# A change to a kernel

A Trainium2 kernel in raw Bass. Each change is traced through the code before it is run; then its result is given, and at the end why.

## The inputs

From the reference program:

~~~python
kernel_name = 'mk_vit_tower_d1_tok_img768_r4_5b4ac8'
~~~

The reference program's inputs, by name, type and shape:

~~~text
x: float32 [64, 3, 224, 224]
L0_tok_W_lin: float32 [192, 768]
L0_tok_b_lin: float32 [192]
L0_tok_cls_token: float32 [1, 192]
L0_attn_Wq: float32 [192, 192]
L0_attn_bq: float32 [192]
L0_attn_Wk: float32 [192, 192]
L0_attn_bk: float32 [192]
L0_attn_Wv: float32 [192, 192]
L0_attn_bv: float32 [192]
L0_ffn_posembed: float32 [16, 192]
L0_ffn_pos_w: float32 [192, 192]
L0_ffn_pos_b: float32 [192]
L0_ffn_gate_w: float32 [192, 192]
L0_ffn_gate_b: float32 [192]
L0_ffn_eg_w: float32 [16, 96, 192]
L0_ffn_eu_w: float32 [16, 96, 192]
L0_ffn_ed_w: float32 [16, 192, 192]
L0_ffn_sg_w: float32 [192, 384]
L0_ffn_su_w: float32 [192, 384]
L0_ffn_sd_w: float32 [384, 192]
L0_ffn_ln_g: float32 [192]
L0_ffn_ln_b: float32 [192]
L0_ffn_m1_w: float32 [192, 192]
L0_ffn_m1_b: float32 [192]
L0_ffn_m2_w: float32 [192, 192]
L0_ffn_m2_b: float32 [192]
~~~

## The kernel

This version passes the check below. Parts that the changes do not touch are left out, as marked.

~~~python
from contextlib import ExitStack
import concourse.bass as bass
from concourse import mybir
ALU = mybir.AluOpType
ACT = mybir.ActivationFunctionType
F32 = mybir.dt.float32
BF16 = mybir.dt.bfloat16
U16 = mybir.dt.uint16
IMAGES, SIDE, PATCH, CHANNELS = 64, 14, 16, 3
TOKENS = SIDE * SIDE + 1
PATCH_DIM = CHANNELS * PATCH * PATCH
PC = PATCH_DIM // 128
D = 192
HALF = D // 2
CHUNK = [99, 98]
E = 16
K = D // 2
SI = 2 * D
ROUNDS = K // 8
ROWS = IMAGES * TOKENS
TILES = -(-ROWS // 128)
PADDED = (TILES + 1) * 128
LO, HI = 16, D // 16
GROUP = 8
GROUPS = 128 // GROUP
WIDE = 512
PARTS = E * K // WIDE
UNITS = GROUPS * PARTS
RING = 3
SHARED = SI // D
BLOCKS = E + SHARED
GATES = E // 2
LOWEST = -3.0e38
SORT_INCS = 2 * 2 * ROUNDS * (E // 2)
PER_STEP = 4
def wait(engine, semaphore, value):
    if isinstance(value, int) and value <= 0:
        return
    engine.wait_ge(semaphore, value)
def phase_a(nc, t, h1_dram, x2_dram):
    with ExitStack() as ctx:
        def sb(name, shape, dt=F32):
            return ctx.enter_context(nc.sbuf_tensor(name, shape, dt))
        def sem(name):
            return ctx.enter_context(nc.semaphore(name))
        n_img = PER_STEP
        wlin = sb("wlin", [128, PC, D])
        base = sb("base", [CHUNK[0], 2, D])
# ... lines 49 to 53 left out
        zeros = sb("zeros", [128, D])
# ... lines 55 to 60 left out
        xn = [sb(f"xn{i}", [CHUNK[0], 2, D]) for i in range(n_img)]
        xnt = [sb(f"xnt{i}", [HALF + 1, 2, TOKENS]) for i in range(n_img)]
        qt = [sb(f"qt{i}", [HALF, 2, TOKENS]) for i in range(n_img)]
        kv = [sb(f"kv{i}", [CHUNK[0], 2, 2 * D]) for i in range(n_img)]
        kvm = [sb(f"kvm{i}", [HALF, 2, D]) for i in range(n_img)]
        h1 = [sb(f"h1_{i}", [CHUNK[0], 2, D]) for i in range(n_img)]
        x2 = [sb(f"x2_{i}", [CHUNK[0], 2, D]) for i in range(n_img)]
        pa = [ctx.enter_context(nc.psum_tensor(f"pa{i}", [128, WIDE], F32)) for i in range(n_img)]
        pb = [ctx.enter_context(nc.psum_tensor(f"pb{i}", [128, WIDE], F32)) for i in range(n_img)]
        s_w = sem("a_weights")
        s_zero = sem("a_zeros")
        s_eps = sem("a_eps")
        s_held = sem("a_vector_waits_passed")
        s_ones = sem("a_ones_row")
        s_in = [sem(f"a_patches_loaded{i}") for i in range(n_img)]
# ... lines 76 to 91 left out
        s_h1 = sem("a_h1")
        s_st2 = sem("a_stats2")
        s_mv2 = sem("a_moments2")
        s_sd2 = sem("a_deviation2")
        s_rs2 = sem("a_reciprocal2")
        s_x2 = sem("a_normed2")
        s_out = sem("a_stored")
        N_W = 6 * 16
        def steps(engine, body):
            body(0)
            with engine.Fori(1, IMAGES // n_img) as it:
                body(it)
        with nc.Block() as block:
            @block.sync
            def _(sp):
                sp.dma_start(wlin[:], t["w_lin"].rearrange("(c p) n -> p c n", p=128)).then_inc(s_w, 16)
                sp.dma_start(base[:], t["base"].rearrange("c p n -> p c n")).then_inc(s_w, 16)
                sp.dma_start(wq[:], t["wq"].rearrange("(c p) n -> p c n", p=HALF)).then_inc(s_w, 16)
                sp.dma_start(bq[:], t["bq"]).then_inc(s_w, 16)
                sp.dma_start(wkv[:], t["wkv"].rearrange("c p n -> p c n")).then_inc(s_w, 16)
                sp.dma_start(ident[:], t["ident"]).then_inc(s_w, 16)
                def body(it):
                    for i in range(n_img):
                        wait(sp, s_emb, n_img * (it - 1) + i + 1)
                        sp.dma_start(patches[i][:], t["patches"][bass.ds(n_img * it + i, 1)]
                                     .rearrange("a p c n -> (a p) c n")).then_inc(s_in[i], 16)
                steps(sp, body)
            @block.gpsimd
            def _(pool):
                nc.gpsimd.memset(zeros[:], 0.0).then_inc(s_zero, 1)
                pool.wait_ge(s_zero, 1)
                for first in range(ROWS, PADDED, 64):
                    for dram in (h1_dram, x2_dram):
                        pool.dma_start(dram[first:first + 64], zeros[0:64, :]).then_inc(s_out, 16)
                def body(it):
                    for i in range(n_img):
                        pool.wait_ge(s_x2, n_img * it + i + 1)
                        row = TOKENS * (n_img * it + i)
                        for c, size in enumerate(CHUNK):
                            first = row + c * CHUNK[0]
                            pool.dma_start(h1_dram[bass.ds(first, size)], h1[i][0:size, c, :]).then_inc(s_out, 16)
                            pool.dma_start(x2_dram[bass.ds(first, size)], x2[i][0:size, c, :]).then_inc(s_out, 16)
                steps(pool, body)
                pool.wait_ge(s_out, 16 * (4 * IMAGES + 2 * (PADDED - ROWS) // 64))
            @block.tensor
            def _(pe):
                pe.wait_ge(s_w, N_W)
                def body(it):
                    def n(i):
                        return n_img * it + i + 1
                    for i in range(n_img):
                        wait(pe, s_qt, n(i) - n_img)
                        wait(pe, s_kv, 2 * (n(i) - n_img))
                        pe.wait_ge(s_in[i], 16 * (it + 1))
                        for c, size in enumerate(CHUNK):
                            for p in range(PC):
# ... lines 148 to 199 left out
            def _(dve):
# ... lines 201 to 204 left out
                dve.wait_ge(s_w, N_W)
                def norm(it, src, dst, s_src, s_stat, s_mom, s_dev, s_rec, s_dst):
                    def n(i):
                        return n_img * it + i + 1
# ... lines 209 to 232 left out
                def body(it):
                    def n(i):
                        return n_img * it + i + 1
                    for i in range(n_img):
                        dve.wait_ge(s_emb, n(i))
                        for c, size in enumerate(CHUNK):
                            op = nc.vector.tensor_tensor(h0[i][0:size, c, :], pa[i][0:size, c * D:(c + 1) * D],
                                                         base[0:size, c, :], ALU.add)
                        op.then_inc(s_h0, 1)
                    norm(it, h0, xn, s_h0, s_st, s_mv, s_sd, s_rs, s_xn)
                    for i in range(n_img):
                        for c, size in enumerate(CHUNK):
                            dve.wait_ge(s_kvp, 2 * (n(i) - 1) + c + 1)
                            nc.vector.tensor_copy(kv[i][0:size, c, :], (pb, pa)[c][i][0:size, 0:2 * D])\
                                .then_inc(s_kv, 1)
                    for i in range(n_img):
                        if i == 0 and not isinstance(it, int):
                            dve.wait_ge(s_out, 16 * (4 * n_img * it + 2 * (PADDED - ROWS) // 64))
                        dve.wait_ge(s_op, n(i))
                        for c, size in enumerate(CHUNK):
                            op = nc.vector.tensor_tensor(h1[i][0:size, c, :], pb[i][0:size, c * D:(c + 1) * D],
                                                         h0[i][0:size, c, :], ALU.add)
                        op.then_inc(s_h1, 1)
                    norm(it, h1, x2, s_h1, s_st2, s_mv2, s_sd2, s_rs2, s_x2)
                steps(dve, body)
            @block.scalar
            def _(act):
                act.wait_ge(s_eps, 1)
                act.wait_ge(s_w, N_W)
                def body(it):
                    def n(i):
                        return n_img * it + i + 1
                    for i in range(n_img):
                        act.wait_ge(s_mv, n(i))
                        for c, size in enumerate(CHUNK):
                            op = nc.scalar.activation(sd[i][0:size, c:c + 1], mv[i][0:size, c, 1:2], ACT.Sqrt,
                                                      bias=eps[0:size, :])
                        op.then_inc(s_sd, 1)
                    for i in range(n_img):
                        act.wait_ge(s_xtp, n(i))
                        nc.scalar.activation(xnt[i][0:HALF, :, :].rearrange("p a b -> p (a b)"),
                                             pb[i][0:HALF, 0:2 * TOKENS], ACT.Copy).then_inc(s_xt, 1)
                    for i in range(n_img):
                        act.wait_ge(s_q, n(i))
                        for e in range(2):
                            op = nc.scalar.activation(qt[i][:, e, :], pa[i][0:HALF, e * TOKENS:(e + 1) * TOKENS],
                                                      ACT.Identity, bias=bq[:, e:e + 1])
                        op.then_inc(s_qt, 1)
                    for i in range(n_img):
                        act.wait_ge(s_mp, n(i))
                        nc.scalar.activation(kvm[i][:].rearrange("p a b -> p (a b)"), pb[i][0:HALF, 0:2 * D],
                                             ACT.Copy, scale=float(D) ** -0.5).then_inc(s_m, 1)
                    for i in range(n_img):
                        act.wait_ge(s_mv2, n(i))
                        for c, size in enumerate(CHUNK):
                            op = nc.scalar.activation(sd[i][0:size, c:c + 1], mv[i][0:size, c, 1:2], ACT.Sqrt,
                                                      bias=eps[0:size, :])
                        op.then_inc(s_sd2, 1)
                steps(act, body)
def phase_b(nc, t, h1_dram, x2_dram, out):
    with ExitStack() as ctx:
        def sb(name, shape, dt=F32):
            return ctx.enter_context(nc.sbuf_tensor(name, shape, dt))
        def sem(name):
            return ctx.enter_context(nc.semaphore(name))
        gatew = sb("gatew", [HALF + 1, 2, E * D])
# ... lines 299 to 304 left out
        m2b = sb("m2b", [1, D])
        cols = sb("cols", [HALF, 6])
        ident = sb("ident_b", [128, 128])
        pick_hi = sb("pick_hi", [128, GROUPS, GROUP * HI], BF16)
        pick_lo = sb("pick_lo", [128, GROUPS, GROUP * LO], BF16)
        gather = sb("gather", [GROUP * LO, 2 * 128 - GROUP])
        own_hi = sb("own_hi", [GROUP * HI, 1])
        own_lo = sb("own_lo", [GROUP * LO, 1])
        ones = sb("ones", [1, 128])
        eps = sb("eps_b", [128, 1])
        xin = sb("xin", [128, D])
        xsh = sb("xsh", [128, D])
        h1t = sb("h1t", [128, D])
        xt = sb("xt", [HALF + 1, 2, 128])
# ... lines 319 to 321 left out
        idx = sb("idx", [128, E, K], U16)
        hi = sb("hi", [128, E * K], BF16)
        lo = sb("lo", [128, E * K], BF16)
        nmax = sb("nmax", [128, E])
        total = sb("total", [128, E])
        rtotal = sb("rtotal", [128, E])
        xbd = sb("xbd", [GROUP * HI, GROUPS, GROUP, LO])
        hi_s = [sb(f"hi_s{r}", [GROUP * HI, WIDE], BF16) for r in range(RING)]
        lo_s = [sb(f"lo_s{r}", [GROUP * LO, WIDE], BF16) for r in range(RING)]
        hot = [sb(f"hot{r}", [GROUP * HI, WIDE]) for r in range(RING)]
        cand = [sb(f"cand{r}", [GROUP * LO, WIDE]) for r in range(RING)]
        kept = [sb(f"kept{r}", [GROUP * LO, WIDE]) for r in range(RING)]
        gwt = [sb(f"gwt{b}", [K, 4, 128]) for b in range(2)]
        silu = [sb(f"silu{b}", [HALF, 2 * 128]) for b in range(2)]
        act_s = [sb(f"act{b}", [HALF, 2 * 128]) for b in range(2)]
        carrier = sb("carrier", [128, 1])
        stats = sb("stats_b", [128, 6])
        mv = sb("mv_b", [128, 2])
# ... lines 340 to 345 left out
        bank = [ctx.enter_context(nc.psum_tensor(f"bank{i}", [128, WIDE], F32)) for i in range(8)]
        acc = bank[0:3]
        p_hi, p_lo, p_cand, p_misc = bank[3], bank[4], bank[5:7], bank[7]
        p_h, p_t, p_y = bank[3:5], bank[5], bank[6]
        s_w = sem("b_weights")
        s_const = sem("b_constants")
        s_held = sem("b_pool_waits_passed")
        s_held_v = sem("b_vector_waits_passed")
        s_pe = sem("b_posembed")
        s_pet = sem("b_posembed_steps")
        s_gw0 = sem("b_gate_weights")
        s_xin = sem("b_x_loaded")
        s_xsh = sem("b_shared_x_loaded")
        s_h1 = sem("b_h1_loaded")
        s_bd = sem("b_block_diagonal_loaded")
# ... lines 361 to 367 left out
        s_nmax = sem("b_negative_max")
        s_exp = sem("b_exponentials")
        s_rt = sem("b_reciprocal_totals")
        s_wt = sem("b_gate_softmax")
        s_hp = sem("b_hi_broadcast")
        s_lp = sem("b_lo_broadcast")
        s_hs = sem("b_hi_copied")
        s_ls = sem("b_lo_copied")
        s_hot = sem("b_one_hot")
        s_mask = sem("b_mask")
        s_cp = sem("b_candidates")
        s_cs = sem("b_candidates_copied")
        s_kept = sem("b_kept")
        s_acc = sem("b_accumulated")
        s_gx = sem("b_gathered_weighted")
# ... lines 383 to 400 left out
        s_o = sem("b_result")
        s_out = sem("b_stored")
        loads = [
            (w_gu[:], t["w_gu"]), (w_dn[:], t["w_dn"]), (ws_gu[:], t["ws_gu"]), (ws_dn[:], t["ws_dn"]),
            (m1[:], t["m1"]), (m2[:], t["m2"]), (m2b[:], t["m2b"]), (cols[:], t["cols"]), (ident[:], t["ident"]),
            (pick_hi[:], t["pick_hi"]), (pick_lo[:], t["pick_lo"]), (gather[:], t["gather"]),
            (own_hi[:], t["own_hi"]), (own_lo[:], t["own_lo"]),
        ]
        N_W = 16 * len(loads)
        def steps(engine, body):
            body(0, 0)
            body(1, 1)
            with engine.Fori(2, TILES - 1, 2) as k:
                body(k, 0)
                body(k + 1, 1)
            body(TILES - 1, 0)
            body(TILES, 1)
        assert TILES % 2 == 1
        with ExitStack() as setup:
# ... lines 420 to 425 left out
            with nc.Block() as block:
                @block.sync
                def _(sp):
                    for dst, src in loads:
                        sp.dma_start(dst, src).then_inc(s_w, 16)
                    sp.dma_start(pos_w, t["pos_w"]).then_inc(s_pe, 16)
                    sp.dma_start(posT[0:HALF, :], t["posT"]).then_inc(s_pe, 16)
                    sp.dma_start(pos_b, t["pos_b"]).then_inc(s_pe, 16)
                    sp.dma_start(raw_w, t["gate_w"]).then_inc(s_pe, 16)
                    for e in range(E):
                        sp.dma_start(gatew[HALF:HALF + 1, 1, e * D:(e + 1) * D], t["gate_b"]).then_inc(s_pe, 16)
                    sp.wait_ge(s_w, N_W)
                @block.gpsimd
                def _(pool):
                    nc.gpsimd.memset(xbd[:], 0.0)
                @block.vector
                def _(dve):
                    nc.vector.memset(eps[:], 1e-6)
                    nc.vector.memset(ones[:], 1.0)
                    nc.vector.memset(xt[HALF:HALF + 1, :, :], 1.0).then_inc(s_const, 1)
                    dve.wait_ge(s_pet, 1)
                    nc.vector.reduce_max(nmax[0:E, 0:1], p_misc[0:E, 0:D], mybir.AxisListType.X).then_inc(s_pet, 1)
                    dve.wait_ge(s_pet, 2)
                    nc.vector.tensor_scalar(nmax[0:E, 1:2], nmax[0:E, 0:1], -1.0, None, ALU.mult).then_inc(s_pet, 1)
                    dve.wait_ge(s_pet, 4)
                    nc.vector.reciprocal(rtotal[0:E, 0:1], total[0:E, 0:1]).then_inc(s_pet, 1)
                    dve.wait_ge(s_pet, 5)
                    nc.vector.tensor_scalar(pe_l, pe_l, rtotal[0:E, 0:1], None, ALU.mult).then_inc(s_pet, 1)
                    dve.wait_ge(s_pet, 7)
                    nc.vector.tensor_copy(pe_t, p_misc[0:HALF, 0:2 * E]).then_inc(s_pet, 1)
                    dve.wait_ge(s_pet, 8)
                    for e in range(E):
                        for f in range(2):
                            op = nc.vector.tensor_scalar(gatew[0:HALF, f, e * D:(e + 1) * D],
                                                         raw_w[:, f * D:(f + 1) * D],
                                                         pe_t[:, f * E + e:f * E + e + 1], None, ALU.mult)
                    op.then_inc(s_gw0, 1)
                @block.scalar
                def _(act):
                    act.wait_ge(s_pet, 3)
                    nc.scalar.activation(pe_l, p_misc[0:E, 0:D], ACT.Exp, bias=nmax[0:E, 1:2],
                                         accum_out=total[0:E, 0:1]).then_inc(s_pet, 1)
                @block.tensor
                def _(pe):
                    pe.wait_ge(s_w, N_W)
                    pe.wait_ge(s_pe, 16 * (4 + E))
                    pe.wait_ge(s_const, 1)
                    for f in range(2):
                        nc.tensor.matmul(p_misc[0:E, 0:D], posT[0:HALF, f * E:(f + 1) * E],
                                         pos_w[:, f * D:(f + 1) * D], start=f == 0, stop=False)
                    nc.tensor.matmul(p_misc[0:E, 0:D], ones[:, 0:E], pos_b, start=False, stop=True)\
                        .then_inc(s_pet, 1)
                    pe.wait_ge(s_pet, 6)
                    for f in range(2):
                        mm = nc.tensor.transpose(p_misc[0:HALF, f * E:(f + 1) * E],
                                                 pe_l[:, f * HALF:(f + 1) * HALF], ident[0:E, 0:E])
                    mm.then_inc(s_pet, 1)
        def is_first(k):
            return isinstance(k, int) and k == 0
        def is_last(k):
            return isinstance(k, int) and k == TILES
        with nc.Block() as block:
            @block.sync
            def _(sp):
                sp.dma_start(xin[:], x2_dram[0:128]).then_inc(s_xin, 16)
                def load_diagonal(tile, k):
                    wait(sp, s_cp, UNITS * (k - 1))
                    rows = x2_dram[bass.ds(128 * tile, 128)].rearrange(
                        "(g t) (h l) -> t h g l", t=GROUP, l=LO)
                    for b in range(GROUP):
                        sp.dma_start(xbd[b * HI:(b + 1) * HI, :, b, :], rows[b]).then_inc(s_bd, 16)
                def body(k, parity):
                    n = k - 1
                    if not is_last(k):
                        sp.wait_ge(s_xtp, k + 1)
                        sp.dma_start(xin[:], x2_dram[bass.ds(128 * (k + 1), 128)] if not is_first(k)
                                     else x2_dram[128:256]).then_inc(s_xin, 16)
                    if not is_first(k):
                        wait(sp, s_xsp, n)
                        sp.dma_start(xsh[:], x2_dram[bass.ds(128 * n, 128)]).then_inc(s_xsh, 16)
                        wait(sp, s_o, n)
                        sp.dma_start(h1t[:], h1_dram[bass.ds(128 * n, 128)]).then_inc(s_h1, 16)
                    if not is_last(k):
                        load_diagonal(k, k + 1)
                    if not is_first(k):
                        sp.wait_ge(s_o, k)
                        sp.dma_start(out[bass.ds(128 * n, 128)], res[:]).then_inc(s_out, 16)
                steps(sp, body)
                sp.wait_ge(s_out, 16 * TILES)
            @block.tensor
            def _(pe):
# ... lines 517 to 535 left out
                def broadcast(k, u):
                    done = UNITS * (k - 1)
                    at = slice((u % PARTS) * WIDE, (u % PARTS + 1) * WIDE)
                    if u == 0:
                        pe.wait_ge(s_cast, 2 * k)
                        wait(pe, s_a, BLOCKS * (k - 1))
                    wait(pe, s_hs, done + u)
                    nc.tensor.matmul(p_hi[0:GROUP * HI, :], pick_hi[:, u // PARTS, :], hi[:, at],
                                     start=True, stop=True).then_inc(s_hp, 1)
                    wait(pe, s_ls, done + u)
                    nc.tensor.matmul(p_lo[:, :], pick_lo[:, u // PARTS, :], lo[:, at],
                                     start=True, stop=True).then_inc(s_lp, 1)
                def candidates(k, u):
                    done = UNITS * (k - 1)
                    if u == 0:
                        pe.wait_ge(s_bd, 16 * GROUP * k)
                    if u < 2:
                        wait(pe, s_yn, k - 1)
                        wait(pe, s_ts, E // 4 * (k - 1))
                    wait(pe, s_cs, done + u - 1)
                    pe.wait_ge(s_hot, done + u + 1)
                    nc.tensor.matmul(p_cand[u % 2][:, :], xbd[:, u // PARTS].rearrange("p a b -> p (a b)"),
                                     hot[u % RING][:], start=True, stop=True).then_inc(s_cp, 1)
                def accumulate(k, u):
                    done = UNITS * (k - 1)
                    grp = u // PARTS
                    if u == 0:
                        wait(pe, s_gx, PARTS * (k - 1))
                    pe.wait_ge(s_kept, done + u + 1)
                    first = 128 - GROUP - GROUP * grp
                    nc.tensor.matmul(acc[u % PARTS][:, :], gather[:, first:first + 128], kept[u % RING][:],
                                     start=grp == 0, stop=grp == GROUPS - 1,
                                     skip_group_check=True).then_inc(s_acc, 1)
                def shared_transposes(k):
                    pe.wait_ge(s_xsh, 16 * k)
# ... lines 571 to 575 left out
                def expert_transposes(k, q):
                    if q == 0:
                        pe.wait_ge(s_gx, PARTS * k)
                    pe.wait_ge(s_cs, UNITS * k)
                    wait(pe, s_ts, E // 4 * (k - 1) + q)
                    for j in range(4):
# ... lines 582 to 584 left out
                def hidden(k, b):
                    if b < 2:
                        pe.wait_ge(s_hs, UNITS * k)
                        pe.wait_ge(s_ls, UNITS * k)
                    wait(pe, s_a, BLOCKS * (k - 1) + b - 1)
                    dst = p_h[b % 2]
# ... lines 591 to 606 left out
                def down(k, b):
                    if b == 0:
                        pe.wait_ge(s_cs, UNITS * k)
                    pe.wait_ge(s_a, BLOCKS * (k - 1) + b + 1)
                    for f in range(2):
# ... lines 612 to 634 left out
                parity_of = [0]
                def body(k, parity):
                    parity_of[0] = parity
                    if not is_last(k):
                        transposes(k)
                    if is_first(k):
                        for q in range(GATES):
                            gates(k, q)
                        return
                    for u in range(-2, UNITS):
                        if u + 2 < UNITS:
                            broadcast(k, u + 2)
                        if 0 <= u + 1 < UNITS:
                            candidates(k, u + 1)
                        if u >= 0:
                            accumulate(k, u)
                        if u % 5 == 2 and u // 5 < GATES and not is_last(k):
                            gates(k, u // 5)
                    shared_transposes(k)
                    for b in range(BLOCKS + 1):
                        if b == SHARED:
                            expert_transposes(k, 0)
                        if b < BLOCKS:
                            hidden(k, b)
                        if b >= 1:
                            down(k, b - 1)
                        if b >= SHARED and (b - SHARED) % 4 == 0 and (b - SHARED) // 4 + 1 < E // 4:
                            expert_transposes(k, (b - SHARED) // 4 + 1)
                    tail(k)
# ... lines 664 to 668 left out
            def _(act):
                def copy_xt(k):
                    act.wait_ge(s_xtp, k + 2)
                    wait(act, s_gp, GATES * (k + 1))
                    nc.scalar.activation(xt[0:HALF].rearrange("p a b -> p (a b)"), p_misc[0:HALF, 0:256],
                                         ACT.Copy).then_inc(s_xt, 1)
                def copy_gates(k, q, parity):
                    act.wait_ge(s_gp, GATES * (k + 1) + q + 1)
                    nc.scalar.activation(g[1 - parity][:, 2 * q:2 * q + 2, :].rearrange("p a b -> p (a b)"),
                                         p_misc[:, 0:2 * D], ACT.Copy).then_inc(s_g, 1)
                def copy_hi(k, u):
                    act.wait_ge(s_hp, UNITS * (k - 1) + u + 1)
                    wait(act, s_hot, UNITS * (k - 1) + u + 1 - RING)
                    nc.scalar.activation(hi_s[u % RING][:], p_hi[0:GROUP * HI, :], ACT.Copy).then_inc(s_hs, 1)
                def copy_lo(k, u):
                    act.wait_ge(s_lp, UNITS * (k - 1) + u + 1)
                    wait(act, s_mask, UNITS * (k - 1) + u + 1 - RING)
                    nc.scalar.activation(lo_s[u % RING][:], p_lo[:, :], ACT.Copy).then_inc(s_ls, 1)
                def copy_candidates(k, u):
                    act.wait_ge(s_cp, UNITS * (k - 1) + u + 1)
                    wait(act, s_kept, UNITS * (k - 1) + u + 1 - RING)
                    nc.scalar.activation(cand[u % RING][:], p_cand[u % 2][:, :], ACT.Copy).then_inc(s_cs, 1)
                def body(k, parity):
                    p = 1 - parity
                    if not is_first(k):
                        act.wait_ge(s_idx, 2 * k)
                        nc.scalar.activation(hi[:], hi[:].bitcast(U16), ACT.Copy).then_inc(s_cast, 1)
                        nc.scalar.activation(lo[:], lo[:].bitcast(U16), ACT.Copy).then_inc(s_cast, 1)
                    if not is_last(k):
                        copy_xt(k)
                    if is_first(k):
                        for q in range(GATES):
                            copy_gates(k, q, parity)
                        return
                    for u in range(-2, UNITS):
                        if u + 2 < UNITS:
                            copy_hi(k, u + 2)
                            copy_lo(k, u + 2)
                        if 0 <= u + 1 < UNITS:
                            copy_candidates(k, u + 1)
                        if u == 3:
                            act.wait_ge(s_nmax, k)
                            for e in range(E):
                                op = nc.scalar.activation(w[p][:, e, :], w[p][:, e, :], ACT.Exp,
                                                          bias=nmax[:, e:e + 1], accum_out=total[:, e:e + 1])
                            op.then_inc(s_exp, 1)
                        if u % 5 == 2 and u // 5 < GATES and not is_last(k):
                            copy_gates(k, u // 5, parity)
                    act.wait_ge(s_xsp, k)
                    nc.scalar.activation(xst[:].rearrange("p a b -> p (a b)"), p_misc[0:HALF, 0:256],
                                         ACT.Copy).then_inc(s_xss, 1)
                    def copy_t(q):
                        act.wait_ge(s_tp, E // 4 * (k - 1) + q + 1)
                        if q >= 2:
                            act.wait_ge(s_h, BLOCKS * (k - 1) + SHARED + 4 * (q - 1))
                        nc.scalar.activation(gwt[q % 2][:].rearrange("p a b -> p (a b)"), p_t[0:K, :],
                                             ACT.Copy).then_inc(s_ts, 1)
                    for b in range(BLOCKS):
                        if b == SHARED:
# ... lines 728 to 733 left out
                    act.wait_ge(s_mv, k)
                    nc.scalar.activation(sd[:], mv[:, 1:2], ACT.Sqrt, bias=eps[:]).then_inc(s_sd, 1)
                    act.wait_ge(s_np, k)
                    for f in range(2):
# ... lines 738 to 748 left out
                steps(act, body)
            @block.gpsimd
            def _(pool):
                def body(k, parity):
                    if is_first(k):
                        return
                    done = UNITS * (k - 1)
                    def mark(u):
                        pool.wait_ge(s_hs, done + u + 1)
                        wait(pool, s_cp, done + u + 1 - RING)
                        pool.sem_inc(s_held, 1)
                        nc.gpsimd.tensor_scalar(hot[u % RING][:], hi_s[u % RING][:], own_hi[:, 0:1], None,
                                                ALU.is_equal).then_inc(s_hot, 1)
                        pool.wait_ge(s_ls, done + u + 1)
                        wait(pool, s_acc, done + u + 1 - RING)
                        pool.sem_inc(s_held, 1)
                        nc.gpsimd.tensor_scalar(kept[u % RING][:], lo_s[u % RING][:], own_lo[:, 0:1], None,
                                                ALU.is_equal).then_inc(s_mask, 1)
                    def keep(u):
                        pool.wait_ge(s_mask, done + u + 1)
                        pool.wait_ge(s_cs, done + u + 1)
                        nc.gpsimd.tensor_tensor(kept[u % RING][:], kept[u % RING][:], cand[u % RING][:],
                                                ALU.mult).then_inc(s_kept, 1)
                    for u in range(UNITS + 1):
                        if u < UNITS:
                            mark(u)
                        if u >= 1:
                            keep(u - 1)
                steps(pool, body)
            @block.vector
            def _(dve):
                def start(k, parity):
                    p = 1 - parity
                    dve.wait_ge(s_sort, SORT_INCS)
                    dve.sem_clear(s_sort)
                    wait(dve, s_lp, UNITS * (k - 1))
                    flat = idx[:].rearrange("p a b -> p (a b)")
                    nc.vector.tensor_scalar(hi[:].bitcast(U16), flat, 4, None,
                                            ALU.logical_shift_right).then_inc(s_idx, 1)
                    nc.vector.tensor_scalar(lo[:].bitcast(U16), flat, LO - 1, None,
                                            ALU.bitwise_and).then_inc(s_idx, 1)
                    nc.vector.tensor_scalar(nmax[:], w[p][:, :, 0], -1.0, None, ALU.mult).then_inc(s_nmax, 1)
                def normalise(k, p):
                    dve.wait_ge(s_exp, k)
# ... lines 793 to 796 left out
                def weigh(k, p, c):
                    if c == 0:
                        dve.wait_ge(s_wt, k)
                        dve.wait_ge(s_acc, UNITS * k)
                    flat = w[p][:].rearrange("p a b -> p (a b)")[:, c * WIDE:(c + 1) * WIDE]
                    nc.vector.tensor_tensor(flat, acc[c][:, :], flat, ALU.mult).then_inc(s_gx, 1)
# ... lines 803 to 807 left out
                def norm_stats(k):
                    dve.wait_ge(s_dn, BLOCKS * k)
                    nc.vector.bn_stats(stats[:], p_y[:, 0:D]).then_inc(s_st, 1)
                def norm_moments(k):
                    dve.wait_ge(s_st, k)
                    dve.sem_inc(s_held_v, 1)
                    nc.vector.bn_aggr(mv[:], stats[:]).then_inc(s_mv, 1)
                def norm_reciprocal(k):
                    dve.wait_ge(s_sd, k)
                    nc.vector.reciprocal(rstd[:], sd[:]).then_inc(s_rs, 1)
# ... lines 818 to 821 left out
                def residual(k):
                    dve.wait_ge(s_h1, 16 * k)
                    wait(dve, s_out, 16 * (k - 1))
                    dve.wait_ge(s_op, k)
                    nc.vector.tensor_tensor(res[:], p_misc[:, 0:D], h1t[:], ALU.add).then_inc(s_o, 1)
                def body(k, parity):
                    p = 1 - parity
                    if not is_first(k):
                        start(k, parity)
                    if not is_last(k):
                        wait(dve, s_tp, E // 4 * (k - 1))
                        dve.wait_ge(s_g, GATES * (k + 1))
                        nc.vector.tensor_copy(carrier[:], eps[:])
                    incs = 0
                    for step in range(ROUNDS * E // 2):
                        pair, r = step // ROUNDS, step % ROUNDS
                        if not is_last(k):
                            feats = [g[parity][:, 2 * pair + i, :] for i in range(2)]
                            tops = [w[parity][:, 2 * pair + i, 8 * r:8 * r + 8] for i in range(2)]
                            for i in range(2):
                                if r:
                                    dve.wait_ge(s_sort, incs - 1)
                                nc.vector.max(tops[i], feats[i]).then_inc(s_sort, 1)
                                incs += 1
                            for i in range(2):
                                dve.wait_ge(s_sort, incs - 1 + i)
                                nc.vector.max_index(idx[:, 2 * pair + i, 8 * r:8 * r + 8], tops[i], feats[i])
                            for i in range(2):
                                nc.vector.match_replace(feats[i], tops[i], feats[i], LOWEST).then_inc(s_sort, 1)
                                incs += 1
                        if is_first(k):
                            continue
                        if step == 8:
                            normalise(k, p)
                        if step == 71:
                            for c in range(PARTS):
                                weigh(k, p, c)
                        if 72 <= step < 72 + BLOCKS:
                            activate(k, step - 72)
                        if step == 91:
                            norm_stats(k)
                            norm_moments(k)
                        if step == 92:
                            norm_reciprocal(k)
                            norm_apply(k)
                        if step == 95:
                            residual(k)
                steps(dve, body)
def build(nc, t, out):
    h1_dram = nc.dram_tensor("h1_scratch", [PADDED, D], F32, kind="Internal").ap()
    x2_dram = nc.dram_tensor("x2_scratch", [PADDED, D], F32, kind="Internal").ap()
    phase_a(nc, t, h1_dram, x2_dram)
    phase_b(nc, t, h1_dram, x2_dram, out)
def kernel(**inputs):
    import ml_dtypes
    import numpy as np
    import concourse.bacc as bacc
    from concourse.bass_utils import run_bass_kernel_spmd
    a = {n.replace("L0_", "").replace("ffn_", "").replace("attn_", ""): np.asarray(v) for n, v in inputs.items()}
    def chunked(m, p=HALF):
        return m.reshape(-1, p, m.shape[-1]).transpose(1, 0, 2)
# ... lines 883 to 896 left out
    t = {
# ... lines 898 to 914 left out
        "m2": chunked(a["m2_w"]),
        "m2b": a["m2_b"][None],
        "cols": np.concatenate([a[n].reshape(2, HALF) for n in ("ln_g", "ln_b", "m1_b")]).T,
        "pick_hi": pick[HI].astype(ml_dtypes.bfloat16),
        "pick_lo": pick[LO].astype(ml_dtypes.bfloat16),
        "gather": gather.astype(np.float32),
        "own_hi": (np.arange(GROUP * HI) % HI).astype(np.float32)[:, None],
        "own_lo": (np.arange(GROUP * LO) % LO).astype(np.float32)[:, None],
    }
    nc = bacc.Bacc("TRN2", target_bir_lowering=False, num_devices=1)
    arrays, aps = {}, {}
    for name, value in t.items():
        value = np.ascontiguousarray(value)
        arrays[f"in_{name}"] = value
        aps[name] = nc.dram_tensor(f"in_{name}", value.shape, mybir.dt.from_np(value.dtype),
                                   kind="ExternalInput").ap()
    out = nc.dram_tensor("out_rows", [TILES * 128, D], F32, kind="ExternalOutput").ap()
# ... lines 932 to 935 left out
~~~

## The check

Each version is built for the chip and then run in the instruction-level simulator with its race detector on. The run must end, and the outputs must be finite and agree with the reference within bounds. A version can fail by a data race, a semaphore race, a deadlock, NaN or inf, wrong values, a read of memory that it has not written, or a refusal by the build. The simulator fills memory that was never written with NaN and refuses most reads of bytes that still belong to an earlier tile. The race detector takes semaphore waits and drains, with what follows from them, as order. Queue order serves between TensorE's matmuls and transposes, except in the row-tile case below; on another engine it does not order a compute instruction's write after an earlier compute instruction's read, whatever the distance. It also counts as data races, when nothing orders them, two engines on one PSUM bank and 32-partition quadrant, reads included; two matmuls from different row tiles of one tiling mode into one bank and quadrant; and two Pool instructions in which different Q7 cores both read or both write the same 16 partitions, the cores being counted from each operand's start partition. A wait on an engine's compute instruction covers its earlier compute instructions. Most reads of SBUF or PSUM bytes last written under another tensor's name are refused, padding included.

## Change 1, to the kernel above

~~~diff
--- before.py
+++ after.py
@@ -33,11 +33,13 @@
 LOWEST = -3.0e38
 SORT_INCS = 2 * 2 * ROUNDS * (E // 2)
 PER_STEP = 4
+STEPS_A = IMAGES // PER_STEP
+SPLIT = 3
 def wait(engine, semaphore, value):
     if isinstance(value, int) and value <= 0:
         return
     engine.wait_ge(semaphore, value)
-def phase_a(nc, t, h1_dram, x2_dram):
+def phase_a(nc, t, h1_dram, x2_dram, parts_dram):
     with ExitStack() as ctx:
         def sb(name, shape, dt=F32):
             return ctx.enter_context(nc.sbuf_tensor(name, shape, dt))
@@ -65,6 +67,8 @@
         kvm = [sb(f"kvm{i}", [HALF, 2, D]) for i in range(n_img)]
         h1 = [sb(f"h1_{i}", [CHUNK[0], 2, D]) for i in range(n_img)]
         x2 = [sb(f"x2_{i}", [CHUNK[0], 2, D]) for i in range(n_img)]
+        parts = [sb(f"parts{i}", [CHUNK[0], SPLIT, 2, D], BF16) for i in range(n_img)]
+        rest = [sb(f"rest{i}", [CHUNK[0], 2, D]) for i in range(n_img)]
         pa = [ctx.enter_context(nc.psum_tensor(f"pa{i}", [128, WIDE], F32)) for i in range(n_img)]
         pb = [ctx.enter_context(nc.psum_tensor(f"pb{i}", [128, WIDE], F32)) for i in range(n_img)]
         s_w = sem("a_weights")
@@ -95,12 +99,15 @@
         s_sd2 = sem("a_deviation2")
         s_rs2 = sem("a_reciprocal2")
         s_x2 = sem("a_normed2")
+        s_part = sem("a_parts")
+        s_pad = sem("a_padding_stored")
         s_out = sem("a_stored")
         N_W = 6 * 16
         def steps(engine, body):
             body(0)
-            with engine.Fori(1, IMAGES // n_img) as it:
+            with engine.Fori(1, STEPS_A - 1) as it:
                 body(it)
+            body(STEPS_A - 1)
         with nc.Block() as block:
             @block.sync
             def _(sp):
@@ -110,29 +117,61 @@
                 sp.dma_start(bq[:], t["bq"]).then_inc(s_w, 16)
                 sp.dma_start(wkv[:], t["wkv"].rearrange("c p n -> p c n")).then_inc(s_w, 16)
                 sp.dma_start(ident[:], t["ident"]).then_inc(s_w, 16)
-                def body(it):
+                def load(it):
                     for i in range(n_img):
                         wait(sp, s_emb, n_img * (it - 1) + i + 1)
                         sp.dma_start(patches[i][:], t["patches"][bass.ds(n_img * it + i, 1)]
                                      .rearrange("a p c n -> (a p) c n")).then_inc(s_in[i], 16)
+                sp.wait_ge(s_zero, 1)
+                for first in range(ROWS, PADDED, 64):
+                    sp.dma_start(h1_dram[first:first + 64], zeros[0:64, :]).then_inc(s_pad, 16)
+                    sp.dma_start(x2_dram[first:first + 64], zeros[0:64, :]).then_inc(s_pad, 16)
+                    for m in range(SPLIT):
+                        sp.dma_start(parts_dram[m, first:first + 64], zeros[0:64, 0:HALF].bitcast(BF16))\
+                            .then_inc(s_pad, 16)
+                sp.wait_ge(s_pad, 16 * (2 + SPLIT) * (PADDED - ROWS) // 64)
+                load(0)
+                def body(it):
+                    if not isinstance(it, int) or it < STEPS_A - 1:
+                        load(it + 1)
+                    for i in range(n_img):
+                        row = TOKENS * (n_img * it + i)
+                        sp.wait_ge(s_part, 4 * (n_img * it + i + 1))
+                        for c, size in enumerate(CHUNK):
+                            rows = bass.ds(row + c * CHUNK[0], size)
+                            sp.dma_start(h1_dram[rows], h1[i][0:size, c, :]).then_inc(s_out, 16)
+                            sp.dma_start(x2_dram[rows], x2[i][0:size, c, :]).then_inc(s_out, 16)
+                            sp.dma_start(parts_dram[:, rows].rearrange("m p n -> p m n"),
+                                         parts[i][0:size, :, c, :]).then_inc(s_out, 16)
                 steps(sp, body)
+                sp.wait_ge(s_out, 16 * 6 * IMAGES)
             @block.gpsimd
             def _(pool):
                 nc.gpsimd.memset(zeros[:], 0.0).then_inc(s_zero, 1)
-                pool.wait_ge(s_zero, 1)
-                for first in range(ROWS, PADDED, 64):
-                    for dram in (h1_dram, x2_dram):
-                        pool.dma_start(dram[first:first + 64], zeros[0:64, :]).then_inc(s_out, 16)
                 def body(it):
                     for i in range(n_img):
                         pool.wait_ge(s_x2, n_img * it + i + 1)
-                        row = TOKENS * (n_img * it + i)
-                        for c, size in enumerate(CHUNK):
-                            first = row + c * CHUNK[0]
-                            pool.dma_start(h1_dram[bass.ds(first, size)], h1[i][0:size, c, :]).then_inc(s_out, 16)
-                            pool.dma_start(x2_dram[bass.ds(first, size)], x2[i][0:size, c, :]).then_inc(s_out, 16)
+                        seen = 4 * (n_img * it + i)
+                        for c, size in enumerate(CHUNK):
+                            op = nc.gpsimd.tensor_tensor(parts[i][0:size, 0, c, :], x2[i][0:size, c, :],
+                                                         zeros[0:size, :], ALU.add)
+                        op.then_inc(s_part, 1)
+                        pool.wait_ge(s_part, seen + 1)
+                        for c, size in enumerate(CHUNK):
+                            op = nc.gpsimd.tensor_tensor(rest[i][0:size, c, :], x2[i][0:size, c, :],
+                                                         parts[i][0:size, 0, c, :], ALU.subtract)
+                        op.then_inc(s_part, 1)
+                        pool.wait_ge(s_part, seen + 2)
+                        for c, size in enumerate(CHUNK):
+                            op = nc.gpsimd.tensor_tensor(parts[i][0:size, 1, c, :], rest[i][0:size, c, :],
+                                                         zeros[0:size, :], ALU.add)
+                        op.then_inc(s_part, 1)
+                        pool.wait_ge(s_part, seen + 3)
+                        for c, size in enumerate(CHUNK):
+                            op = nc.gpsimd.tensor_tensor(parts[i][0:size, 2, c, :], rest[i][0:size, c, :],
+                                                         parts[i][0:size, 1, c, :], ALU.subtract)
+                        op.then_inc(s_part, 1)
                 steps(pool, body)
-                pool.wait_ge(s_out, 16 * (4 * IMAGES + 2 * (PADDED - ROWS) // 64))
             @block.tensor
             def _(pe):
                 pe.wait_ge(s_w, N_W)
@@ -246,8 +285,8 @@
                             nc.vector.tensor_copy(kv[i][0:size, c, :], (pb, pa)[c][i][0:size, 0:2 * D])\
                                 .then_inc(s_kv, 1)
                     for i in range(n_img):
-                        if i == 0 and not isinstance(it, int):
-                            dve.wait_ge(s_out, 16 * (4 * n_img * it + 2 * (PADDED - ROWS) // 64))
+                        if i == 0 and not (isinstance(it, int) and it == 0):
+                            dve.wait_ge(s_out, 16 * 6 * n_img * it)
                         dve.wait_ge(s_op, n(i))
                         for c, size in enumerate(CHUNK):
                             op = nc.vector.tensor_tensor(h1[i][0:size, c, :], pb[i][0:size, c * D:(c + 1) * D],
@@ -289,7 +328,7 @@
                                                       bias=eps[0:size, :])
                         op.then_inc(s_sd2, 1)
                 steps(act, body)
-def phase_b(nc, t, h1_dram, x2_dram, out):
+def phase_b(nc, t, h1_dram, x2_dram, parts_dram, out):
     with ExitStack() as ctx:
         def sb(name, shape, dt=F32):
             return ctx.enter_context(nc.sbuf_tensor(name, shape, dt))
@@ -308,8 +347,8 @@
         pick_hi = sb("pick_hi", [128, GROUPS, GROUP * HI], BF16)
         pick_lo = sb("pick_lo", [128, GROUPS, GROUP * LO], BF16)
         gather = sb("gather", [GROUP * LO, 2 * 128 - GROUP])
-        own_hi = sb("own_hi", [GROUP * HI, 1])
-        own_lo = sb("own_lo", [GROUP * LO, 1])
+        minus_hi = sb("minus_hi", [GROUP * HI, 1])
+        minus_lo = sb("minus_lo", [GROUP * LO, 1])
         ones = sb("ones", [1, 128])
         eps = sb("eps_b", [128, 1])
         xin = sb("xin", [128, D])
@@ -325,11 +364,12 @@
         nmax = sb("nmax", [128, E])
         total = sb("total", [128, E])
         rtotal = sb("rtotal", [128, E])
-        xbd = sb("xbd", [GROUP * HI, GROUPS, GROUP, LO])
+        xbd = sb("xbd", [GROUP * HI, SPLIT, GROUPS, GROUP, LO], BF16)
         hi_s = [sb(f"hi_s{r}", [GROUP * HI, WIDE], BF16) for r in range(RING)]
         lo_s = [sb(f"lo_s{r}", [GROUP * LO, WIDE], BF16) for r in range(RING)]
-        hot = [sb(f"hot{r}", [GROUP * HI, WIDE]) for r in range(RING)]
+        hot = [sb(f"hot{r}", [GROUP * HI, WIDE], BF16) for r in range(RING)]
         cand = [sb(f"cand{r}", [GROUP * LO, WIDE]) for r in range(RING)]
+        mask = [sb(f"mask{r}", [GROUP * LO, WIDE], BF16) for r in range(RING)]
         kept = [sb(f"kept{r}", [GROUP * LO, WIDE]) for r in range(RING)]
         gwt = [sb(f"gwt{b}", [K, 4, 128]) for b in range(2)]
         silu = [sb(f"silu{b}", [HALF, 2 * 128]) for b in range(2)]
@@ -349,7 +389,6 @@
         p_h, p_t, p_y = bank[3:5], bank[5], bank[6]
         s_w = sem("b_weights")
         s_const = sem("b_constants")
-        s_held = sem("b_pool_waits_passed")
         s_held_v = sem("b_vector_waits_passed")
         s_pe = sem("b_posembed")
         s_pet = sem("b_posembed_steps")
@@ -371,8 +410,8 @@
         s_wt = sem("b_gate_softmax")
         s_hp = sem("b_hi_broadcast")
         s_lp = sem("b_lo_broadcast")
-        s_hs = sem("b_hi_copied")
-        s_ls = sem("b_lo_copied")
+        s_hs = sem("b_hi_distance")
+        s_ls = sem("b_lo_distance")
         s_hot = sem("b_one_hot")
         s_mask = sem("b_mask")
         s_cp = sem("b_candidates")
@@ -404,7 +443,7 @@
             (w_gu[:], t["w_gu"]), (w_dn[:], t["w_dn"]), (ws_gu[:], t["ws_gu"]), (ws_dn[:], t["ws_dn"]),
             (m1[:], t["m1"]), (m2[:], t["m2"]), (m2b[:], t["m2b"]), (cols[:], t["cols"]), (ident[:], t["ident"]),
             (pick_hi[:], t["pick_hi"]), (pick_lo[:], t["pick_lo"]), (gather[:], t["gather"]),
-            (own_hi[:], t["own_hi"]), (own_lo[:], t["own_lo"]),
+            (minus_hi[:], t["minus_hi"]), (minus_lo[:], t["minus_lo"]),
         ]
         N_W = 16 * len(loads)
         def steps(engine, body):
@@ -490,10 +529,11 @@
                 sp.dma_start(xin[:], x2_dram[0:128]).then_inc(s_xin, 16)
                 def load_diagonal(tile, k):
                     wait(sp, s_cp, UNITS * (k - 1))
-                    rows = x2_dram[bass.ds(128 * tile, 128)].rearrange(
-                        "(g t) (h l) -> t h g l", t=GROUP, l=LO)
-                    for b in range(GROUP):
-                        sp.dma_start(xbd[b * HI:(b + 1) * HI, :, b, :], rows[b]).then_inc(s_bd, 16)
+                    for m in range(SPLIT):
+                        rows = parts_dram[m, bass.ds(128 * tile, 128)].rearrange(
+                            "(g t) (h l) -> t h g l", t=GROUP, l=LO)
+                        for b in range(GROUP):
+                            sp.dma_start(xbd[b * HI:(b + 1) * HI, m, :, b, :], rows[b]).then_inc(s_bd, 16)
                 def body(k, parity):
                     n = k - 1
                     if not is_last(k):
@@ -548,14 +588,17 @@
                 def candidates(k, u):
                     done = UNITS * (k - 1)
                     if u == 0:
-                        pe.wait_ge(s_bd, 16 * GROUP * k)
+                        pe.wait_ge(s_bd, 16 * SPLIT * GROUP * k)
                     if u < 2:
                         wait(pe, s_yn, k - 1)
                         wait(pe, s_ts, E // 4 * (k - 1))
                     wait(pe, s_cs, done + u - 1)
                     pe.wait_ge(s_hot, done + u + 1)
-                    nc.tensor.matmul(p_cand[u % 2][:, :], xbd[:, u // PARTS].rearrange("p a b -> p (a b)"),
-                                     hot[u % RING][:], start=True, stop=True).then_inc(s_cp, 1)
+                    for m in range(SPLIT):
+                        mm = nc.tensor.matmul(p_cand[u % 2][:, :],
+                                              xbd[:, m, u // PARTS].rearrange("p a b -> p (a b)"),
+                                              hot[u % RING][:], start=m == 0, stop=m == SPLIT - 1)
+                    mm.then_inc(s_cp, 1)
                 def accumulate(k, u):
                     done = UNITS * (k - 1)
                     grp = u // PARTS
@@ -678,12 +721,22 @@
                                          p_misc[:, 0:2 * D], ACT.Copy).then_inc(s_g, 1)
                 def copy_hi(k, u):
                     act.wait_ge(s_hp, UNITS * (k - 1) + u + 1)
-                    wait(act, s_hot, UNITS * (k - 1) + u + 1 - RING)
-                    nc.scalar.activation(hi_s[u % RING][:], p_hi[0:GROUP * HI, :], ACT.Copy).then_inc(s_hs, 1)
+                    nc.scalar.activation(hi_s[u % RING][:], p_hi[0:GROUP * HI, :], ACT.Abs,
+                                         bias=minus_hi[:]).then_inc(s_hs, 1)
+                def mark_hi(k, u):
+                    act.wait_ge(s_hs, UNITS * (k - 1) + u + 1)
+                    wait(act, s_cp, UNITS * (k - 1) + u + 1 - RING)
+                    nc.scalar.activation(hot[u % RING][:], hi_s[u % RING][:], ACT.Relu, bias=1.0,
+                                         scale=-1.0).then_inc(s_hot, 1)
                 def copy_lo(k, u):
                     act.wait_ge(s_lp, UNITS * (k - 1) + u + 1)
-                    wait(act, s_mask, UNITS * (k - 1) + u + 1 - RING)
-                    nc.scalar.activation(lo_s[u % RING][:], p_lo[:, :], ACT.Copy).then_inc(s_ls, 1)
+                    nc.scalar.activation(lo_s[u % RING][:], p_lo[:, :], ACT.Abs,
+                                         bias=minus_lo[:]).then_inc(s_ls, 1)
+                def mark_lo(k, u):
+                    act.wait_ge(s_ls, UNITS * (k - 1) + u + 1)
+                    wait(act, s_kept, UNITS * (k - 1) + u + 1 - RING)
+                    nc.scalar.activation(mask[u % RING][:], lo_s[u % RING][:], ACT.Relu, bias=1.0,
+                                         scale=-1.0).then_inc(s_mask, 1)
                 def copy_candidates(k, u):
                     act.wait_ge(s_cp, UNITS * (k - 1) + u + 1)
                     wait(act, s_kept, UNITS * (k - 1) + u + 1 - RING)
@@ -704,6 +757,8 @@
                         if u + 2 < UNITS:
                             copy_hi(k, u + 2)
                             copy_lo(k, u + 2)
+                            mark_hi(k, u + 2)
+                            mark_lo(k, u + 2)
                         if 0 <= u + 1 < UNITS:
                             copy_candidates(k, u + 1)
                         if u == 3:
@@ -753,27 +808,12 @@
                     if is_first(k):
                         return
                     done = UNITS * (k - 1)
-                    def mark(u):
-                        pool.wait_ge(s_hs, done + u + 1)
-                        wait(pool, s_cp, done + u + 1 - RING)
-                        pool.sem_inc(s_held, 1)
-                        nc.gpsimd.tensor_scalar(hot[u % RING][:], hi_s[u % RING][:], own_hi[:, 0:1], None,
-                                                ALU.is_equal).then_inc(s_hot, 1)
-                        pool.wait_ge(s_ls, done + u + 1)
+                    for u in range(UNITS):
                         wait(pool, s_acc, done + u + 1 - RING)
-                        pool.sem_inc(s_held, 1)
-                        nc.gpsimd.tensor_scalar(kept[u % RING][:], lo_s[u % RING][:], own_lo[:, 0:1], None,
-                                                ALU.is_equal).then_inc(s_mask, 1)
-                    def keep(u):
                         pool.wait_ge(s_mask, done + u + 1)
                         pool.wait_ge(s_cs, done + u + 1)
-                        nc.gpsimd.tensor_tensor(kept[u % RING][:], kept[u % RING][:], cand[u % RING][:],
+                        nc.gpsimd.tensor_tensor(kept[u % RING][:], mask[u % RING][:], cand[u % RING][:],
                                                 ALU.mult).then_inc(s_kept, 1)
-                    for u in range(UNITS + 1):
-                        if u < UNITS:
-                            mark(u)
-                        if u >= 1:
-                            keep(u - 1)
                 steps(pool, body)
             @block.vector
             def _(dve):
@@ -870,8 +910,9 @@
 def build(nc, t, out):
     h1_dram = nc.dram_tensor("h1_scratch", [PADDED, D], F32, kind="Internal").ap()
     x2_dram = nc.dram_tensor("x2_scratch", [PADDED, D], F32, kind="Internal").ap()
-    phase_a(nc, t, h1_dram, x2_dram)
-    phase_b(nc, t, h1_dram, x2_dram, out)
+    parts_dram = nc.dram_tensor("parts_scratch", [SPLIT, PADDED, D], BF16, kind="Internal").ap()
+    phase_a(nc, t, h1_dram, x2_dram, parts_dram)
+    phase_b(nc, t, h1_dram, x2_dram, parts_dram, out)
 def kernel(**inputs):
     import ml_dtypes
     import numpy as np
@@ -918,8 +959,8 @@
         "pick_hi": pick[HI].astype(ml_dtypes.bfloat16),
         "pick_lo": pick[LO].astype(ml_dtypes.bfloat16),
         "gather": gather.astype(np.float32),
-        "own_hi": (np.arange(GROUP * HI) % HI).astype(np.float32)[:, None],
-        "own_lo": (np.arange(GROUP * LO) % LO).astype(np.float32)[:, None],
+        "minus_hi": -(np.arange(GROUP * HI) % HI).astype(np.float32)[:, None],
+        "minus_lo": -(np.arange(GROUP * LO) % LO).astype(np.float32)[:, None],
     }
     nc = bacc.Bacc("TRN2", target_bir_lowering=False, num_devices=1)
     arrays, aps = {}, {}
~~~

### Trace

1. The diff, hunk by hunk.
- Constants: `STEPS_A` = 16, `SPLIT` = 3; `phase_a` gains `parts_dram`.
- Phase a buffers: `parts{i}` [99,3,2,192] BF16 and `rest{i}` [99,2,192] F32, four of each; semaphores `s_part`, `s_pad`.
- `steps`: body(0), Fori(1,15), body(15).
- SP: padding stores, `load(it + 1)` ahead, and all stores of `h1`, `x2`, `parts`. Pool: stores go, four pairs of `tensor_tensor` come.
- DVE: the `s_out` wait becomes `16 * 6 * n_img * it`.
- Phase b: `minus_hi/lo` for `own_hi/lo`; `xbd` BF16 with SPLIT; `hot` BF16; new `mask`; `s_held` gone.
- `load_diagonal`: 24 DMAs per tile. `candidates`: three matmuls. ACT: Abs, then Relu, in place of Copy and Pool's `is_equal`. Pool: only the product. Host: negated constants and the new DRAM tensor.

2. Padding. ROWS = 64·197 = 12608, TILES = 99, PADDED = 12800, so 192 rows in 3 chunks. Each chunk issues 2 + 3 = 5 DMAs, 15 in all. The wait is `16 * (2 + SPLIT) * (PADDED - ROWS) // 64` = 15360 // 64 = 240 = 16·15. `zeros[0:64, 0:HALF].bitcast(BF16)` is 96 fp32, hence 192 bf16, matching a row of `parts_dram`.

3. Who orders Pool's reads of `zeros` now that `pool.wait_ge(s_zero, 1)` is gone? SP waits `s_zero`, then `s_pad`, then issues `load(0)`. PE waits `s_in[i]`, DVE waits `s_emb`, and Pool waits `s_x2`. The memset therefore precedes the first `tensor_tensor` through that chain, closed by SP's `sp.wait_ge(s_zero, 1)`.

4. Loads. SP does load(0), then body(0) does load(1), body(14) does load(15), body(15) none. load(1) for i=0 waits `s_emb` >= 1, and load(15) waits 4·14+1 = 57, the previous user of that buffer. PE waits `s_in[i]` >= 16·(it+1), and the next increment is issued only after `s_emb` of this step, so that wait cannot be filled early. SP needs no store of step `it` before giving PE the patches of step `it + 1`, so no cycle appears here.

5. Stores. Image 0 waits `s_part` >= 4, image 63 waits 256. Each image issues 6 DMAs, so 384 in total, and the final wait is 16·6·64 = 6144. DVE waits before `h1` at it=1 for 384, the 24 DMAs of step 0. Step 1's stores need `s_part` of step 1, which needs `x2` written after this wait, so the count is exact. At it=15 it is an int, and the new condition `not (isinstance(it, int) and it == 0)` still waits. SP's store of `h1` has its data because Pool waited `s_x2`, and that wait covers DVE's earlier writes.

6. Can `parts` or `rest` be overwritten while read? `rest[0]` of step 1 is written after `s_x2` >= 5, which follows DVE's `s_out` wait. Those stores followed SP's `s_part` >= 16, covering all Pool reads of step 0, so queue order is not relied on. Inside an image, waits seen+1, seen+2, seen+3 order each read after its write. All operands start at partition 0, so each Q7 core keeps its own rows. `rest` = x − p0, p1 = bf16(rest), p2 = bf16(rest − p1): the value is kept to about 24 bits.

7. The store `parts_dram[:, rows].rearrange("m p n -> p m n")` is [size,3,192] against `parts[i][0:size, :, c, :]`, the same shape and dtype; partitions come from dim 0. No cast, so it is legal on SP: the Trainium skill (DMA: Bandwidth & Descriptors) ties only casting and accumulation to GpSimd.

8. `xbd`. Per m and b, the destination is [12,16,16] and `rows[b]` is [h,g,l] = [12,16,16]. 24 DMAs give `s_bd` 384 per tile, and PE waits `16 * SPLIT * GROUP * k`. `load_diagonal(k, k + 1)` waits `s_cp` >= 48·k, all candidates of the earlier tile, including the last of three matmuls. The memset covers all of `xbd` in the setup block. Tile 98 covers rows 12544 to 12671, with the tail zeroed by the padding stores. `s_bd` ends at 384·99 = 38016, where the old end was 12672. Does a semaphore hold that? The Trainium skill does not say; nothing printed gives a width, so a small doubt stays.

9. `hi_s`: `copy_hi(u)` lost its `s_hot` wait, and its old reader `mark_hi(u-3)` is on the same ACT queue, whose order does not count for a write after a read. Tested with u=3: `copy_hi` waits `s_hp` >= done+4, from PE broadcast(3) at loop index 1. At index 0 PE ran candidates(1), behind `pe.wait_ge(s_hot, done + u + 1)` = done+2, which covers `mark_hi(0)`. At u=47, candidates(45) waited done+46, past `mark_hi(44)`. At a new k, candidates(47) waited the whole previous count. Ordered.

10. `lo_s`: `copy_lo(3)` waits `s_lp` from broadcast(3). Earlier, accumulate(0) waited `s_kept` >= done+1, and Pool's product 0 waited `s_mask` >= done+1, which is `mark_lo(0)`. At u=47, accumulate(44) plays the same part; at a new k, accumulate(47) does.

11. `hot[u % 3]` is written after `s_cp` >= done+u−2, the candidates of u−3. `mask` is written after `s_kept` >= done+u−2, the product of u−3. `kept` is written after `s_acc` >= done+u−2. `cand` still waits on `s_kept`. The removed Pool waits guarded only these rings and their inputs. ACT's own reads wait on `s_hs` and `s_ls`, so same-engine read-after-write is covered.

12. Deadlock? ACT at index v marks v+2, needing candidates(v−1) and product(v−1). candidates(v−1) is PE index v−2, and needs `mark_hi(v-1)` from ACT index v−3. Product(v−1) needs `mark_lo(v-1)` (ACT v−3), `copy_candidates(v-1)` (ACT v−2) and accumulate(v−4). PE candidates(v+1) needs `mark_hi(v+1)` from ACT v−1. Every dependency points backwards. At v=−2 and −1 the waits lie in the previous tile; at v=47 no new mark is issued. Gate copies keep their positions.

13. Values. |hi − own| is an integer up to 11 and |lo − own| one up to 15, exact in bf16; relu(1 − d) is 1 only at d=0. `minus_hi` is [96,1] and `minus_lo` [128,1], both among `loads` and waited through `s_w` before phase b's second block. Abs and Relu are filler in every set by the Trainium skill (ScalarE: Activation LUTs). `bias=1.0` is an immediate constant; it asks for no unwritten buffer in the printed code.

14. PSUM. Three matmuls accumulate in one of bank 5 or 6, `start` on m=0, `stop` on m=2; no other group sits open in that bank. `wait(pe, s_cs, done + u - 1)` frees it before the first. The end of the group is signalled by `mm.then_inc(s_cp, 1)`, so ACT reads the finished sum. `p_hi` and `p_lo` are freed by `s_hs` and `s_ls`, which the Abs reads raise.

15. Space. Phase a grows 15360 bytes, phase b 4096 (`xbd` 8192 to 12288; `hot` shrinks by what `mask` adds). The phase b total cannot be formed because several buffers are left out. Parts of `norm`, `hidden`, `transposes` and others are left out too.

16. Weighing. No printed access is left unordered, and no count disagrees. The riskiest new access is the Abs write of `hi_s`/`lo_s` without its own wait, closed by PE's `pe.wait_ge(s_hot, done + u + 1)` and `pe.wait_ge(s_kept, done + u + 1)` ahead of the next broadcast. Remaining doubts are the 38016 count and phase b space. The expectation is a pass.

Verdict before the run: it passes the check (chance of passing: 73 in 100).

### Result

The version passed the check.

## Why change 1 passed

A near version was refused by the build:

~~~text
AssertionError: tensor_tensor on nc.gpsimd: is_equal with in0 dt.bfloat16, in1 dt.float32 and out dt.float32 has no Pool-engine datapath: with a floating-point out the Pool engine runs only pow, or add, subtract and mult on floating-point inputs (neuron-cc: NCC_IBIR766 "the Pool engine only supports pow/add/subtract/mult for float TensorTensor", or NCC_IXCG966 / NCC_IXCG083 when in0 is a 32- or 64-bit integer); use nc.vector.tensor_tensor
  line 820, in _: steps(pool, body)
  line 450, in steps: body(1, 1)
  line 817, in body: mark(u)
  line 807, in mark: nc.gpsimd.tensor_tensor(kept[u % RING][:], lo_s[u % RING][:],
~~~

From that version to this one (the hunks that bear on the fault; 4 others are left out):

~~~diff
--- before.py
+++ after.py
@@ -370,4 +370,5 @@
         hot = [sb(f"hot{r}", [GROUP * HI, WIDE], BF16) for r in range(RING)]
         cand = [sb(f"cand{r}", [GROUP * LO, WIDE]) for r in range(RING)]
+        mask = [sb(f"mask{r}", [GROUP * LO, WIDE], BF16) for r in range(RING)]
         kept = [sb(f"kept{r}", [GROUP * LO, WIDE]) for r in range(RING)]
         gwt = [sb(f"gwt{b}", [K, 4, 128]) for b in range(2)]
@@ -730,6 +731,11 @@
                 def copy_lo(k, u):
                     act.wait_ge(s_lp, UNITS * (k - 1) + u + 1)
-                    wait(act, s_mask, UNITS * (k - 1) + u + 1 - RING)
-                    nc.scalar.activation(lo_s[u % RING][:], p_lo[:, :], ACT.Copy).then_inc(s_ls, 1)
+                    nc.scalar.activation(lo_s[u % RING][:], p_lo[:, :], ACT.Abs,
+                                         bias=minus_lo[:]).then_inc(s_ls, 1)
+                def mark_lo(k, u):
+                    act.wait_ge(s_ls, UNITS * (k - 1) + u + 1)
+                    wait(act, s_kept, UNITS * (k - 1) + u + 1 - RING)
+                    nc.scalar.activation(mask[u % RING][:], lo_s[u % RING][:], ACT.Relu, bias=1.0,
+                                         scale=-1.0).then_inc(s_mask, 1)
                 def copy_candidates(k, u):
                     act.wait_ge(s_cp, UNITS * (k - 1) + u + 1)
@@ -753,4 +759,5 @@
                             copy_lo(k, u + 2)
                             mark_hi(k, u + 2)
+                            mark_lo(k, u + 2)
                         if 0 <= u + 1 < UNITS:
                             copy_candidates(k, u + 1)
@@ -802,20 +809,10 @@
                         return
                     done = UNITS * (k - 1)
-                    def mark(u):
-                        pool.wait_ge(s_ls, done + u + 1)
+                    for u in range(UNITS):
                         wait(pool, s_acc, done + u + 1 - RING)
-                        nc.gpsimd.tensor_tensor(kept[u % RING][:], lo_s[u % RING][:],
-                                                own_lo[:, 0:1].to_broadcast([GROUP * LO, WIDE]),
-                                                ALU.is_equal).then_inc(s_mask, 1)
-                    def keep(u):
                         pool.wait_ge(s_mask, done + u + 1)
                         pool.wait_ge(s_cs, done + u + 1)
-                        nc.gpsimd.tensor_tensor(kept[u % RING][:], kept[u % RING][:], cand[u % RING][:],
+                        nc.gpsimd.tensor_tensor(kept[u % RING][:], mask[u % RING][:], cand[u % RING][:],
                                                 ALU.mult).then_inc(s_kept, 1)
-                    for u in range(UNITS + 1):
-                        if u < UNITS:
-                            mark(u)
-                        if u >= 1:
-                            keep(u - 1)
                 steps(pool, body)
             @block.vector
~~~

The easiest place to break was the mask comparison on Pool. The near version ran `nc.gpsimd.tensor_tensor(kept[u % RING][:], lo_s[u % RING][:], ...` with `ALU.is_equal`, and the builder refused it: `is_equal` on bf16 and fp32 inputs with an fp32 out has "no Pool-engine datapath". The rule comes from the message: with a floating-point out, Pool's `tensor_tensor` runs only pow, or add, subtract and mult on floating-point inputs.

This version has no comparison. ACT writes |lo − own| with `ACT.Abs, bias=minus_lo[:]`, then `ACT.Relu, bias=1.0, scale=-1.0`, which is 1 only at distance 0. Pool keeps `tensor_tensor(kept, mask, cand, ALU.mult)`, and phase a's new Pool operations are add and subtract, all in the allowed list. The kernel before the change compared with `nc.gpsimd.tensor_scalar`, a different instruction that the check accepted.

Moving the mask also removed the wait on `s_mask` before `lo_s` is rewritten. PE's `pe.wait_ge(s_kept, done + u + 1)` in `accumulate` replaces it: it precedes the broadcast that the rewrite waits for, and Pool's product had waited on `s_mask`. For `hi_s`, `pe.wait_ge(s_hot, done + u + 1)` does the same.

On a chip. No chip run of this version is shown, and a pass in the simulator leaves that open.

The trace in hindsight. The forecast was right. Steps 9 and 10 close the rings whose waits were removed, and step 12 closes the cycle question; recounting u=3 and u=47 gives the same slots and values. The omission is the near version's fault: no step asks whether each new Pool `tensor_tensor` operation and dtype mix is legal, although step 7 asks this of the DMA. Step 16 therefore names the `hi_s`/`lo_s` rewrite as riskiest and leaves Pool legality open. Step 8's doubt about `s_bd` reaching 384·99 = 38016 is settled for the simulator only, and step 15's phase b space doubt is settled for this build. The orderings of steps 3, 5 and 6 rest in part on the increments of `s_emb` and `s_x2`, which stand in left-out lines.

To carry over. When a comparison or other elementwise work is moved on or off Pool, check each Pool `tensor_tensor` by operation and operand dtypes against the builder's list, then find which remaining wait covers every ring whose own wait went with the move.
